# A change to a kernel

A Trainium2 kernel in raw Bass. Each change is traced through the code before it is run; then its result is given, and at the end why.

## The inputs

From the reference program:

~~~python
kernel_name = 'mk_adaln_d2_jaxref_r8_8990a8'
~~~

The reference program's inputs, by name, type and shape:

~~~text
L0_attn_hidden_states: float32 [4, 1024, 128]
L0_attn_Wq: float32 [128, 1024]
L0_attn_Wk: float32 [128, 256]
L0_attn_Wv: float32 [128, 256]
L0_attn_Wo: float32 [1024, 128]
L0_ffn_gate_w: float32 [8, 128]
L0_ffn_w1: float32 [8, 128, 352]
L0_ffn_w2: float32 [8, 176, 128]
L0_c: float32 [4, 128]
L0_wmod: float32 [128, 768]
L1_attn_W_in: float32 [128, 256]
L1_attn_conv_w: float32 [128, 1, 4]
L1_attn_conv_b: float32 [128]
L1_attn_W_xproj: float32 [128, 33]
L1_attn_log_A: float32 [128, 16]
L1_attn_D_param: float32 [128]
L1_attn_W_out: float32 [128, 128]
L1_ffn_router_w: float32 [128, 8]
L1_ffn_w1: float32 [8, 128, 512]
L1_ffn_w2: float32 [8, 512, 128]
L1_ffn_bias: float32 [1, 1, 128]
L1_c: float32 [4, 128]
L1_wmod: float32 [128, 768]
~~~

## The kernel

This version passes the check below. Parts that the changes do not touch are left out, as marked.

~~~python
from contextlib import ExitStack
import numpy as np
import concourse.bass as bass
from concourse import mybir
F32 = mybir.dt.float32
F32R = mybir.dt.float32r
BF16 = mybir.dt.bfloat16
ALU = mybir.AluOpType
ACT = mybir.ActivationFunctionType
AX = mybir.AxisListType.X
P = 128
BATCH, SEQ, HID = 4, 1024, 128
TOK = BATCH * SEQ
TILES = TOK // P
TPB = SEQ // P
BANK = 512
H, HKV, D = 16, 4, 64
E0, F0 = 8, 176
E1, F1 = 8, 512
NST = 16
TAPS = 4
CAPACITY = TOK // E1
THETA = 10000.0
EPS = 1e-5
NEG = -1e30
class Count:
    def __init__(self, sem):
        self.sem, self.value = sem, 0
class Queues:
    ENGINES = ("tensor", "vector", "scalar", "gpsimd", "sync")
    def __init__(self, nc, ctx):
        self.nc, self.ctx = nc, ctx
        self.todo = {e: [] for e in self.ENGINES}
        self.counts = {}
        self.met = {}
    def count(self, name):
        if name not in self.counts:
            self.counts[name] = Count(self.ctx.enter_context(self.nc.semaphore(name)))
        return self.counts[name]
    def put(self, engine, issue, wait=(), signal=None, step=1):
        todo = self.todo[engine]
        for name, value in wait:
            if self.met.get((engine, name), 0) < value:
                self.met[engine, name] = value
                todo.append((None, self.counts[name].sem, value))
        if signal is None:
            todo.append((issue, None, 0))
            return None
        count = self.count(signal)
        count.value += step
        todo.append((issue, count.sem, step))
        return signal, count.value
    def pe(self, issue, wait=(), signal=None):
        return self.put("tensor", issue, wait, signal)
    def dve(self, issue, wait=(), signal=None):
        return self.put("vector", issue, wait, signal)
    def act(self, issue, wait=(), signal=None):
        return self.put("scalar", issue, wait, signal)
    def pool(self, issue, wait=(), signal=None):
        return self.put("gpsimd", issue, wait, signal)
    def dma(self, out, in_, signal, wait=(), engine="sync"):
        if in_.dtype == F32R:
            out, in_ = out.bitcast(F32), in_.bitcast(F32)
        return self.put(engine, lambda e: e.dma_start(out, in_), wait, signal, 16)
    def run(self):
        todo, self.todo = self.todo, {e: [] for e in self.ENGINES}
        def emit(e, items):
            for issue, sem, n in items:
                if issue is None:
                    e.wait_ge(sem, n)
                elif sem is None:
                    issue(e)
                else:
                    issue(e).then_inc(sem, n)
        with self.nc.Block() as block:
            for name in self.ENGINES:
                if todo[name]:
                    def body(e, items=todo[name]):
                        emit(e, items)
                    {"tensor": block.tensor, "vector": block.vector, "scalar": block.scalar,
                     "gpsimd": block.gpsimd, "sync": block.sync}[name](body)
def modulation(q, nc, layer, c_t, wmod, mod_t, gate_bc):
    with ExitStack() as ctx:
        ct = ctx.enter_context(nc.sbuf_tensor(f"ct{layer}", [P, BATCH], F32))
        sct = ctx.enter_context(nc.sbuf_tensor(f"sct{layer}", [P, BATCH], F32))
        wm = ctx.enter_context(nc.sbuf_tensor(f"wm{layer}", [P, 6 * HID], F32))
        sign = ctx.enter_context(nc.sbuf_tensor(f"sign{layer}", [P, BATCH, HID], F32))
        size = ctx.enter_context(nc.sbuf_tensor(f"size{layer}", [P, BATCH, HID], F32))
        ps_col = ctx.enter_context(nc.psum_tensor(f"ps_col{layer}", [P, 6, BATCH], F32))
        ps_row = [ctx.enter_context(nc.psum_tensor(f"ps_row{layer}{w}", [P, BATCH, HID], F32)) for w in range(2)]
        in_c = q.dma(ct[:, :], c_t, "mod_in")
        in_w = q.dma(wm[:, :], wmod, "mod_in")
        got_c = q.act(lambda e: e.activation(sct[:, :], ct[:, :], ACT.Silu), [in_w], "mod_silu")
        for j in range(6):
            cols = q.pe(lambda e, j=j: e.matmul(ps_col[:, j, :], wm[:, j * HID:(j + 1) * HID], sct[:, :],
                                                start=True, stop=True), [got_c, in_w], "mod_pe")
        t = q.dve(lambda e: e.tensor_copy(mod_t[:, :, :], ps_col[:, :, :]), [cols], "mod_dve")
        for j in (1, 4):
            q.dve(lambda e, j=j: e.tensor_scalar(mod_t[:, j, :], ps_col[:, j, :], 1.0, None, ALU.add), [t], "mod_dve")
        for w, j in enumerate((2, 5)):
            for b in range(BATCH):
                rows = q.pe(lambda e, w=w, j=j, b=b: e.matmul(
                    ps_row[w][:, b, :], sct[:, b:b + 1].to_broadcast([P, P]), wm[:, j * HID:(j + 1) * HID],
                    start=True, stop=True), (), "mod_pe")
            t = q.dve(lambda e, w=w: e.tensor_scalar(sign[:, :, :], ps_row[w][:, :, :], 0.0, 2.0, ALU.is_ge, ALU.mult),
                      [rows, t], "mod_dve")
            t = q.dve(lambda e: e.tensor_scalar(sign[:, :, :], sign[:, :, :], -1.0, None, ALU.add), [t], "mod_dve")
            t = q.dve(lambda e, w=w: e.tensor_tensor(size[:, :, :], ps_row[w][:, :, :], sign[:, :, :], ALU.mult),
                      [t], "mod_dve")
            t = q.dve(lambda e, w=w: e.scalar_tensor_tensor(gate_bc[w][:, :, :], size[:, :, :], 0.25, sign[:, :, :],
                                                            ALU.max, ALU.mult), [t], "mod_dve")
        q.run()
def layernorm_t(q, nc, name, x, mod_t, shift, scale, h_t, ident, eps):
    with ExitStack() as ctx:
        stats = ctx.enter_context(nc.sbuf_tensor(f"stats{name}", [P, TILES, 6], F32))
        mv = ctx.enter_context(nc.sbuf_tensor(f"mv{name}", [P, TILES, 2], F32))
        std = ctx.enter_context(nc.sbuf_tensor(f"std{name}", [P, TILES], F32))
        rstd = ctx.enter_context(nc.sbuf_tensor(f"rstd{name}", [P, TILES], F32))
        nmr = ctx.enter_context(nc.sbuf_tensor(f"nmr{name}", [P, TILES], F32))
        xn = ctx.enter_context(nc.sbuf_tensor(f"xn{name}", [P, TILES, HID], F32))
        ps = [ctx.enter_context(nc.psum_tensor(f"ps_ln{name}{i}", [P, BANK], F32)) for i in range(4)]
        for i in range(TILES):
            t = q.dve(lambda e, i=i: e.bn_stats(stats[:, i, :], x[:, i, :]), (), "ln_stats")
        for i in range(TILES):
            t = q.dve(lambda e, i=i: e.bn_aggr(mv[:, i, :], stats[:, i, :]), [t], "ln_stats")
        t_std = q.act(lambda e: e.activation(std[:, :], mv[:, :, 1], ACT.Sqrt, bias=eps[:, 0:1]), [t], "ln_std")
        t = q.dve(lambda e: e.reciprocal(rstd[:, :], std[:, :]), [t_std], "ln_stats")
        t = q.dve(lambda e: e.scalar_tensor_tensor(nmr[:, :], mv[:, :, 0], -1.0, rstd[:, :], ALU.mult, ALU.mult),
                  [t], "ln_stats")
        free = [None] * 4
        for i in range(TILES):
            put = q.dve if i % 2 else q.pool
            t_n = put(lambda e, i=i: e.tensor_scalar(xn[:, i, :], x[:, i, :], rstd[:, i:i + 1], nmr[:, i:i + 1],
                                                     ALU.mult, ALU.add), [t], "ln_norm_dve" if i % 2 else "ln_norm_pool")
            n = i // 4
            w = [t_n] + ([free[n % 4]] if i % 4 == 0 and free[n % 4] else [])
            t_t = q.pe(lambda e, i=i, n=n: e.transpose(ps[n % 4][:, (i % 4) * P:(i % 4 + 1) * P], xn[:, i, :],
                                                       ident[:, :]), w, "ln_tr")
            if i % 4 == 3:
                b = i // TPB
                cols = slice(n * BANK, (n + 1) * BANK)
                if n % 2:
                    free[n % 4] = q.dve(lambda e, n=n, b=b, cols=cols: e.tensor_scalar(
                        h_t[:, cols], ps[n % 4][:, :], mod_t[:, scale, b:b + 1], mod_t[:, shift, b:b + 1],
                        ALU.mult, ALU.add), [t_t], "ln_out_dve")
                else:
                    free[n % 4] = q.act(lambda e, n=n, b=b, cols=cols: e.activation(
                        h_t[:, cols], ps[n % 4][:, :], ACT.Identity, bias=mod_t[:, shift, b:b + 1],
                        scale=mod_t[:, scale, b:b + 1]), [t_t], "ln_out_act")
        q.run()
def attention(q, nc, a, h_t, gate_bc, ident, ident_b):
    G = H // HKV
    NPAIR = G // 2
    NQB = SEQ // P
    NCH = SEQ // BANK
    x = h_t[:, :].rearrange("p (t n) -> p t n", n=HID)
    with ExitStack() as ctx:
        def sb(name, shape, dt=F32):
            return ctx.enter_context(nc.sbuf_tensor(name, shape, dt))
        def pb(name, shape):
            return ctx.enter_context(nc.psum_tensor(name, shape, F32))
# ... lines 162 to 210 left out
        state = {"at": 0, "m_free": [], "o_free": [], "v_done": {}}
        def take(n):
            if state["at"] + n > 4:
                state["at"] = 0
            i = state["at"]
            state["at"] = (i + n) % 4
            return range(i, i + n), ring[:, i * BANK:(i + n) * BANK], sum((ring_free[j] for j in range(i, i + n)), [])
        def release(banks, tokens):
            for j in banks:
                ring_free[j] = tokens
# ... lines 221 to 224 left out
        def project(g):
# ... lines 226 to 228 left out
            def begin_v():
# ... lines 230 to 238 left out
                state["v_done"][g] = t
            def begin(weights, c):
                n = state["rotations"] = state.get("rotations", -1) + 1
                i = n % 2
                banks, ps, free = take(1)
                cols = slice(b * SEQ + c * BANK, b * SEQ + (c + 1) * BANK)
                cc = slice(c * BANK, (c + 1) * BANK)
                t = q.pe(lambda e: e.matmul(ps, weights, h_t[:, cols], start=True, stop=True), [loaded] + free, "proj_pe")
                old = state.get(("split", i), [])
                q.dve(lambda e: e.tensor_tensor(rot[i][:, :], ps, cos[:, cc], ALU.mult), [t] + old, "rot_dve")
                t = q.dve(lambda e: e.stream_shuffle(other[i][:, :], ps, [k ^ 1 for k in range(32)]), (), "rot_dve")
                release(banks, [t])
                t = q.pool(lambda e: e.tensor_tensor(other[i][:, :], other[i][:, :], sin[:, cc], ALU.mult), [t], "rot_pool")
                t = q.pool(lambda e: e.tensor_tensor(rot[i][:, :], rot[i][:, :], other[i][:, :], ALU.add), [t], "rot_pool")
                return i, t
            def begin_k(c):
                begun.append((split_k, c, *begin(wk[:, kv, :, :], c)))
            def begin_q(pair, c):
                w0 = (kv * NPAIR + pair) * P
                begun.append((split_q(pair), c, *begin(wq[:, w0:w0 + P], c)))
# ... lines 259 to 272 left out
            def split_q(pair):
                def run(c, i, t):
                    cc = slice(c * BANK, (c + 1) * BANK)
                    hi = []
                    for odd in range(2):
                        lo = D if odd else 0
                        h = 2 * pair + odd
                        t_hi = q.dve(lambda e, lo=lo, h=h: e.tensor_copy(x1[buf][lo:lo + D, h, cc], rot[i][lo:lo + D, :]),
                                     [t] + x_free.get((g - 2, pair), []), "q_split")
                        hi.append(t_hi)
                        ready_x[g, h, c] = q.dma(x2[buf][lo:lo + D, h, cc], x1[buf][lo:lo + D, h, cc],
                                                 f"x2_q{buf}", [t_hi, consts] + x_free.get((g - 2, pair), []))
                    for odd in range(2):
                        lo, far = (D, 0) if odd else (0, D)
                        h = 2 * pair + odd
                        t = q.dve(lambda e, lo=lo, far=far, h=h: e.tensor_tensor(
                            x1[buf][far:far + D, h, cc], rot[i][lo:lo + D, :], x1[buf][lo:lo + D, h, cc].bitcast(F32),
                            ALU.subtract), [hi[odd]], "q_split")
                        ready_x[g, h] = [t]
                    state["split", i] = [t]
                return run
            def split():
                f, c, i, t = begun.pop(0)
                f(c, i, t)
            def both(f, *args):
                def run():
                    f(*args)
                    if len(begun) > 1:
                        split()
                return run
# ... lines 303 to 306 left out
        def first_pass(g):
# ... lines 308 to 310 left out
            def exp_of(i):
                banks, ps, n, col, t_m = waiting.pop(0)
                t_e = q.act(lambda e: e.activation(ps[:, 0:n], ps[:, 0:n], ACT.Exp, bias=neg_m[buf][:, col:col + 1],
                                                   accum_out=row_l[buf][:, col:col + 1]), [t_m], "s1_exp")
                release(banks, [t_e])
                state["last_exp"] = t_e
            def unit(h, qb):
                def run():
                    n = (qb + 1) * P
                    banks, ps, free = take(-(-n // BANK))
                    col = h * NQB + qb
                    qs = slice(qb * P, (qb + 1) * P)
                    first = True
                    for c0 in range(0, n, BANK):
                        c1 = min(c0 + BANK, n)
                        diag = c1 == n
                        q.pe(lambda e, c0=c0, c1=c1: e.matmul(ps[:, c0:c1], x1[buf][:, h, qs], k1[g % 3][:, c0:c1],
                                                              start=True, stop=False),
                             (ready_k[g] + ready_x[g, h] + free) if first else ())
                        q.pe(lambda e, c0=c0, c1=c1, diag=diag: e.matmul(
                            ps[:, c0:c1], x1[buf][:, h, qs], kl_dup[:, c0:c1], start=False, stop=not diag))
                        first = False
                    t = q.pe(lambda e: e.matmul(ps[:, n - P:n], ident_b[:, :], mask_b[:, 0, :], start=False, stop=True),
                             [t_mask], "s1_pe")
                    t_m = q.dve(lambda e: e.tensor_reduce(neg_m[buf][:, col:col + 1], ps[:, 0:n], AX, ALU.max, negate=True),
                                [t] + state.get(("lse_free", g - 2), []), "s1_max")
                    a_done[g] = [t]
                    waiting.append((banks, ps, n, col, t_m))
                    if len(waiting) > 1:
                        exp_of(0)
# ... lines 341 to 368 left out
        def second_pass(g):
# ... lines 370 to 380 left out
            def product():
                (pair, c, kb, off, _, last), t_p, n = pending.pop(0)
                w = BANK - off
                for odd in range(2):
                    wait = [t_p[odd]] + ([state["v_done"][g]] + state["o_free"] if kb == 0 else [])
                    t = q.pe(lambda e, odd=odd: e.matmul(
                        ps_o[odd * D:(odd + 1) * D, off:BANK], v[buf][:, kb, :],
# ... lines 388 to 395 left out
            def step(item):
                def run():
                    pair, c, kb, off, diag, last = item
                    w = BANK - off
                    q0 = c * BANK + off
                    n = state.setdefault("steps", 0)
                    state["steps"] += 1
                    tokens = []
                    for odd in range(2):
                        h = 2 * pair + odd
                        ks = slice(kb * P, (kb + 1) * P)
                        wait = state.get(("s_free", odd), []) + state["rows", buf] + [ready_x[g, G - 1, NCH - 1]]
                        q.pe(lambda e, odd=odd, h=h, ks=ks: e.matmul(
                            ps_s[odd][:, 0:w], k1[g % 3][:, ks], x1[buf][:, h, q0:q0 + w], start=True, stop=False), wait)
                        t = q.pe(lambda e, odd=odd, h=h, ks=ks: e.matmul(
                            ps_s[odd][:, 0:w], k2[g % 3][odd][:, ks], x2[buf][:, h, q0:q0 + w], start=False, stop=not diag),
                            (), None if diag else "s2_pe")
                        if diag:
                            t = q.pe(lambda e, odd=odd: e.matmul(ps_s[odd][:, 0:P], ident_b[:, :], mask_b[:, 1, :],
                                                                 start=False, stop=True), (), "s2_pe")
                        t = q.act(lambda e, odd=odd: e.activation(prob[2 * (n % 2) + odd][:, 0:w], ps_s[odd][:, 0:w],
                                                                  ACT.Exp), [t] + state.get(("prob", n % 2), []), "s2_exp")
                        state["s_free", odd] = [t]
                        tokens.append(t)
                    x_free[g, pair] = [("s2_pe", q.counts["s2_pe"].value)]
                    if pending:
                        product()
                    pending.append((item, tokens, n))
# ... lines 424 to 429 left out
        def output(b):
            x_in = q.dma(x[:, b * TPB:(b + 1) * TPB, :], a["x"][b].rearrange("(t p) n -> p t n", p=P), f"x_again{b % 2}",
                         [h_done[b]])
            for n in range(TPB // 4):
# ... lines 434 to 442 left out
                t_s = q.dve(lambda e, b=b: e.tensor_tensor(
                    scaled[:, :, :], ps_m[:, :].rearrange("p (j n) -> p j n", j=4),
                    gate_bc[:, b:b + 1, :].to_broadcast([P, 4, HID]), ALU.mult), [t] + state.get("res", []), "wo_scale")
                state["m_free"] = [t_s]
                state["res"] = [q.pool(lambda e, tile=tile: e.tensor_tensor(
                    x[:, tile:tile + 4, :], x[:, tile:tile + 4, :], scaled[:, :, :], ALU.add), [t_s, x_in], "wo_add")]
            state["wo_pe"] = [t]
        h_done = {}
        groups = BATCH * HKV
        order = []
        def spread(steps, start):
            total = sum(cost for cost, _ in steps)
            used = 0.0
            for cost, step in steps:
                order.append((start + used / total, step))
                used += cost
            return total
        for g in range(groups):
            def projected(g=g):
                h_done[g // HKV] = ("proj_pe", q.counts["proj_pe"].value)
            turn = project(g)
            before_pair_1 = sum(cost for cost, _ in turn[:2 * NCH])
            total = spread(turn + [(0.0, projected)] + first_pass(g), g)
            lag = before_pair_1 / total
            spread(second_pass(g), g + 1 + lag - 1e-6)
        for _, step in sorted(order, key=lambda item: item[0]):
            step()
        q.run()
def route(q, nc, name, ctx, h_t, gate, loaded, iota, tri, capacity):
    NE = 8
    shape = [P, TILES, NE]
    combine = ctx.enter_context(nc.sbuf_tensor(f"combine{name}", shape, F32))
    with ExitStack() as own:
        def sb(n, s=shape):
            return own.enter_context(nc.sbuf_tensor(f"{n}{name}", s, F32))
        ps = own.enter_context(nc.psum_tensor(f"ps_route{name}", shape, F32))
        prob, tmp, cand = sb("r_prob"), sb("r_tmp"), sb("r_cand")
        mask = [sb("r_mask0"), sb("r_mask1")]
        top = [sb("r_top0", [P, TILES]), sb("r_top1", [P, TILES])]
        red = sb("r_red", [P, TILES])
        for i in range(TILES):
            t = q.pe(lambda e, i=i: e.matmul(ps[:, i, :], h_t[:, i * P:(i + 1) * P], gate[:, :], start=True, stop=True),
                     [loaded], "route_pe")
        chain = [t]
        def dve(f):
            chain[0] = q.dve(f, [chain[0]], "route_dve")
        def over(v):
            return v[:, :].rearrange("p (t o) -> p t o", o=1).to_broadcast(shape)
        io = iota[:, :].rearrange("p (o n) -> p o n", o=1).to_broadcast(shape)
        dve(lambda e: e.tensor_reduce(red[:, :], ps[:, :, :], AX, ALU.max))
        dve(lambda e: e.tensor_tensor(tmp[:, :, :], ps[:, :, :], over(red), ALU.subtract))
        chain[0] = q.act(lambda e: e.activation(tmp[:, :, :], tmp[:, :, :], ACT.Exp), [chain[0]], "route_exp")
        dve(lambda e: e.tensor_reduce(red[:, :], tmp[:, :, :], AX, ALU.add))
        dve(lambda e: e.reciprocal(red[:, :], red[:, :]))
        dve(lambda e: e.tensor_tensor(prob[:, :, :], tmp[:, :, :], over(red), ALU.mult))
        dve(lambda e: e.tensor_copy(tmp[:, :, :], prob[:, :, :]))
        for k in range(2):
            m, tp = mask[k], top[k]
            dve(lambda e, tp=tp: e.tensor_reduce(tp[:, :], tmp[:, :, :], AX, ALU.max))
            dve(lambda e, tp=tp: e.tensor_tensor(cand[:, :, :], tmp[:, :, :], over(tp), ALU.is_equal))
            dve(lambda e: e.tensor_scalar(cand[:, :, :], cand[:, :, :], -float(NE), float(NE), ALU.mult, ALU.add))
            dve(lambda e: e.tensor_tensor(cand[:, :, :], cand[:, :, :], io, ALU.add))
            dve(lambda e: e.tensor_reduce(red[:, :], cand[:, :, :], AX, ALU.min))
            dve(lambda e, m=m: e.tensor_tensor(m[:, :, :], io, over(red), ALU.is_equal))
            if k == 0:
                dve(lambda e, m=m: e.scalar_tensor_tensor(tmp[:, :, :], m[:, :, :], -2.0, tmp[:, :, :], ALU.mult, ALU.add))
        if capacity is None:
            dve(lambda e: e.tensor_tensor(red[:, :], top[0][:, :], top[1][:, :], ALU.add))
            dve(lambda e: e.tensor_scalar(red[:, :], red[:, :], 1e-20, None, ALU.add))
            dve(lambda e: e.reciprocal(red[:, :], red[:, :]))
            for k in range(2):
                dve(lambda e, k=k: e.tensor_tensor(top[k][:, :], top[k][:, :], red[:, :], ALU.mult))
        else:
            ones = sb("r_ones", [P, P])
            t_one = q.pool(lambda e: e.memset(ones[:, :], 1.0), (), "route_pool")
            ps_rank = own.enter_context(nc.psum_tensor(f"ps_rank{name}", shape, F32))
            ps_tot = own.enter_context(nc.psum_tensor(f"ps_tot{name}", shape, F32))
            run_a, run_b = sb("r_run_a"), sb("r_run_b")
            for k in range(2):
                t = q.pe(lambda e, k=k: e.matmul(ps_rank[:, :, :], tri[:, :], mask[k][:, :, :], start=True, stop=True),
                         [chain[0], t_one], "rank_pe")
                chain[0] = q.pe(lambda e, k=k: e.matmul(ps_tot[:, :, :], ones[:, :], mask[k][:, :, :], start=True, stop=True),
                                (), "rank_pe")
                dve(lambda e: e.memset(run_a[:, 0:1, :], 0.0))
                dve(lambda e: e.tensor_copy(run_a[:, 1:TILES, :], ps_tot[:, 0:TILES - 1, :]))
                src, dst = run_a, run_b
                s = 1
                while s < TILES:
                    dve(lambda e, s=s, src=src, dst=dst: e.tensor_copy(dst[:, 0:s, :], src[:, 0:s, :]))
                    dve(lambda e, s=s, src=src, dst=dst: e.tensor_tensor(
                        dst[:, s:TILES, :], src[:, s:TILES, :], src[:, 0:TILES - s, :], ALU.add))
                    src, dst = dst, src
                    s *= 2
                dve(lambda e, src=src: e.tensor_tensor(src[:, :, :], src[:, :, :], ps_rank[:, :, :], ALU.add))
                dve(lambda e, src=src, k=k: e.scalar_tensor_tensor(mask[k][:, :, :], src[:, :, :], float(capacity),
                                                                   mask[k][:, :, :], ALU.is_lt, ALU.mult))
        dve(lambda e: e.tensor_tensor(tmp[:, :, :], mask[0][:, :, :], over(top[0]), ALU.mult))
        dve(lambda e: e.tensor_tensor(cand[:, :, :], mask[1][:, :, :], over(top[1]), ALU.mult))
        dve(lambda e: e.tensor_tensor(combine[:, :, :], tmp[:, :, :], cand[:, :, :], ALU.add))
        q.run()
    return combine
def experts(q, nc, name, x, h_t, combine, gate_bc, up, down, fp, gated, bias_bc):
    NE = 8
    NCHUNK = TOK // BANK
    NF = 2 if gated else 4
    with ExitStack() as ctx:
        def sb(n, s):
            return ctx.enter_context(nc.sbuf_tensor(f"{n}{name}", s, F32))
        hid = [sb(f"hid{i}", [fp, NF, BANK]) for i in range(2)]
        silu = [sb(f"silu{i}", [fp, BANK]) for i in range(2)]
        acc = [sb(f"acc{i}", [P, 4, HID]) for i in range(2)]
        part = [sb(f"part{i}", [P, 4, HID]) for i in range(2)]
        ps_up = [ctx.enter_context(nc.psum_tensor(f"ps_up{name}{i}", [P, 2, BANK], F32)) for i in range(3)]
        ps_dn = [ctx.enter_context(nc.psum_tensor(f"ps_dn{name}{i}", [P, 4, HID], F32)) for i in range(2)]
        up_free, dn_free = [[], [], []], [[], []]
        hid_free, part_free, silu_free = [[], []], [[], []], [[], []]
        acc_done = {}
        units = [(n, e) for n in range(NCHUNK) for e in range(NE)]
        made = {}
        def up_stage(k):
            n, e = units[k]
            cols = slice(n * BANK, (n + 1) * BANK)
            for j in range(2):
                r = (2 * k + j) % 3
# ... lines 567 to 584 left out
        def down_stage(k):
            n, e = units[k]
            ps = ps_dn[k % 2]
            for i in range(4):
                for f in range(NF):
                    t = q.pe(lambda en, i=i, f=f: en.matmul(ps[:, i, :], hid[k % 2][:, f, i * P:(i + 1) * P], down(e, f),
                                                            start=f == 0, stop=f == NF - 1),
                             [made[k]] + dn_free[k % 2] if i == 0 and f == 0 else (), "dn_pe" if i == 3 and f == NF - 1 else None)
            hid_free[k % 2] = [t]
            w = combine[:, 4 * n:4 * n + 4, e:e + 1].to_broadcast([P, 4, HID])
            a = acc[n % 2]
            if e == 0:
                t = q.dve(lambda en: en.tensor_tensor(a[:, :, :], ps[:, :, :], w, ALU.mult),
                          [t] + acc_done.get(n - 2, []), "dn_dve")
                dn_free[k % 2] = [t]
                acc_done[n] = [t]
                return
            pt = part[k % 2]
            t = q.dve(lambda en: en.tensor_tensor(pt[:, :, :], ps[:, :, :], w, ALU.mult), [t] + part_free[k % 2], "dn_dve")
            dn_free[k % 2] = [t]
            t = q.pool(lambda en: en.tensor_tensor(a[:, :, :], a[:, :, :], pt[:, :, :], ALU.add),
                       [t] + acc_done[n], "dn_add")
            part_free[k % 2] = [t]
            acc_done[n] = [t]
            if e == NE - 1:
                b = n * 4 // TPB
                if bias_bc is not None:
                    t = q.pool(lambda en: en.tensor_tensor(a[:, :, :], a[:, :, :],
                                                           bias_bc[:, :, :].to_broadcast([P, 4, HID]), ALU.add),
                               [t], "dn_add")
                t = q.pool(lambda en: en.tensor_tensor(a[:, :, :], a[:, :, :], gate_bc[:, b:b + 1, :].to_broadcast([P, 4, HID]),
                                                       ALU.mult), [t], "dn_add")
                t = q.pool(lambda en: en.tensor_tensor(x[:, 4 * n:4 * n + 4, :], x[:, 4 * n:4 * n + 4, :], a[:, :, :], ALU.add),
                           [t], "dn_add")
                acc_done[n] = [t]
        for k in range(len(units)):
            up_stage(k)
            if k:
                down_stage(k - 1)
        down_stage(len(units) - 1)
        q.run()
def selective_scan(q, nc, a, x, h_t, gate_bc):
    FG = P // NST
    NG = HID // FG
    with ExitStack() as ctx:
        def sb(n, s=(P, SEQ), dt=F32):
            return ctx.enter_context(nc.sbuf_tensor(f"m_{n}", list(s), dt))
        def pb(n, s):
            return ctx.enter_context(nc.psum_tensor(f"m_{n}", s, F32))
        w_in, w_x, w_out = sb("w_in", (P, 2 * HID)), sb("w_x", (P, 2 * NST + 1)), sb("w_out", (P, HID))
# ... lines 635 to 669 left out
        nw = [0]
        def product(lhs, cols, wait):
            i = nw[0] % 2
            nw[0] += 1
            return i, q.pe(lambda e, i=i: e.matmul(ps_w[i][:, :], lhs, cols, start=True, stop=True),
                           wait + w_free[i], "mw_pe")
# ... lines 676 to 726 left out
        def groups(b):
            k = b % 2
            pend = []
            def gather(g, r, t_hc):
                for c in range(SEQ // BANK):
                    w0 = P - FG - FG * g
                    t = q.pe(lambda e, c=c: e.matmul(ps_y[c][:, :], fold[:, w0:w0 + P], hc[r][:, c * BANK:(c + 1) * BANK],
                                                     start=g == 0, stop=g == NG - 1),
                             [t_hc] + (old.get(("ysum", b - 1), []) if g == 0 else []), "my_pe")
                old["hc", r] = [t]
                return t
# ... lines 738 to 771 left out
            for n in range(TPB // 4):
# ... lines 773 to 779 left out
                t_s = q.dve(lambda e, i=i: e.tensor_tensor(
                    scaled[:, :, :], ps_w[i][:, :].rearrange("p (j n) -> p j n", j=4),
                    gate_bc[:, b:b + 1, :].to_broadcast([P, 4, HID]), ALU.mult), [t_o] + old.get("res", []), "mo_dve")
                w_free[i] = [t_s]
                tile = b * TPB + n * 4
                old["res"] = [q.pool(lambda e, tile=tile: e.tensor_tensor(
                    x[:, tile:tile + 4, :], x[:, tile:tile + 4, :], scaled[:, :, :], ALU.add), [t_s], "mo_add")]
        for _ in prepare(0):
            pass
        for b in range(BATCH):
            ahead = prepare(b + 1) if b + 1 < BATCH else iter(())
            for _ in groups(b):
                next(ahead, None)
                next(ahead, None)
            for _ in ahead:
                pass
        q.run()
def program(nc, a, out):
    with ExitStack() as ctx:
        q = Queues(nc, ctx)
        def sb(name, shape, dt=F32):
            return ctx.enter_context(nc.sbuf_tensor(name, shape, dt))
        ident, ident_b = sb("ident", [P, P]), sb("ident_b", [P, P], BF16)
        eps = sb("eps", [P, 1])
        first_h = sb("first_h", [P, TOK])
        mod_t = [sb(f"mod_t{i}", [P, 6, BATCH]) for i in range(2)]
        gates = [[sb(f"gate0{w}", [P, BATCH, HID]) for w in range(2)]]
        q.dma(ident[:, :], a["ident"], "in0")
        with nc.sbuf_tensor("x_in", [P, TILES, HID], F32) as x_in:
          t = q.dma(x_in[:, :, :], a["x"].rearrange("b (t p) n -> p (b t) n", p=P), "in0")
          q.dve(lambda e: e.tensor_copy(ident_b[:, :], ident[:, :]), [t], "c0")
          q.dve(lambda e: e.memset(eps[:, :], EPS), (), "c0")
          modulation(q, nc, 0, a["c_t0"], a["wmod0"], mod_t[0], gates[0])
          layernorm_t(q, nc, "0", x_in, mod_t[0], 0, 1, first_h, ident, eps)
        attention(q, nc, a, first_h, gates[0][0], ident, ident_b)
        x = first_h[:, :].rearrange("p (t n) -> p t n", n=HID)
        h_t = sb("h_t", [P, TOK])
        gates.append([sb(f"gate1{w}", [P, BATCH, HID]) for w in range(2)])
        modulation(q, nc, 1, a["c_t1"], a["wmod1"], mod_t[1], gates[1])
        layernorm_t(q, nc, "1", x, mod_t[0], 3, 4, h_t, ident, eps)
        with ExitStack() as own:
            w1 = own.enter_context(nc.sbuf_tensor("w1_0", [P, E0, 4, F0 // 2], F32))
            w2 = own.enter_context(nc.sbuf_tensor("w2_0", [F0 // 2, E0, 2, HID], F32))
            gate = own.enter_context(nc.sbuf_tensor("gate_0", [P, E0], F32))
            iota = own.enter_context(nc.sbuf_tensor("iota_0", [P, E0], F32))
            q.dma(gate[:, :], a["gate_w"], "in1")
            t = q.dma(iota[:, :], a["iota"], "in1")
            src = a["w1_0"].rearrange("e h (s c f) -> h e c s f", s=2, c=2)
            for e_ in range(E0):
                for c in range(2):
                    t = q.dma(w1[:, e_, 2 * c:2 * c + 2, :], src[:, e_, c, :, :], "in1")
            t = q.dma(w2[:, :, :, :], a["w2_0"].rearrange("e (c f) n -> f e c n", c=2), "in1")
            combine = route(q, nc, "0", own, h_t, gate, t, iota, None, None)
            experts(q, nc, "0", x, h_t, combine, gates[0][1], lambda e, j: w1[:, e, j, :], lambda e, f: w2[:, e, f, :],
                    F0 // 2, True, None)
        layernorm_t(q, nc, "2", x, mod_t[1], 0, 1, h_t, ident, eps)
        selective_scan(q, nc, a, x, h_t, gates[1][0])
        layernorm_t(q, nc, "3", x, mod_t[1], 3, 4, h_t, ident, eps)
        with ExitStack() as own:
            w1 = own.enter_context(nc.sbuf_tensor("w1_1", [P, E1, F1], F32))
            w2 = own.enter_context(nc.sbuf_tensor("w2_1", [P, E1, F1 // P, HID], F32))
            gate = own.enter_context(nc.sbuf_tensor("gate_1", [P, E1], F32))
            iota = own.enter_context(nc.sbuf_tensor("iota_1", [P, E1], F32))
            tri = own.enter_context(nc.sbuf_tensor("tri", [P, P], F32))
            bias = own.enter_context(nc.sbuf_tensor("bias", [P, 1, HID], F32))
            q.dma(gate[:, :], a["router_w"], "in2")
            q.dma(iota[:, :], a["iota"], "in2")
            q.dma(tri[:, :], a["tri"], "in2")
            q.dma(bias[:, :, :], a["bias"].to_broadcast([P, 1, HID]), "in2")
            q.dma(w1[:, :, :], a["w1_1"].rearrange("e h f -> h e f"), "in2")
            t = q.dma(w2[:, :, :, :], a["w2_1"].rearrange("e (c f) n -> f e c n", f=P), "in2")
            combine = route(q, nc, "1", own, h_t, gate, t, iota, tri, CAPACITY)
            experts(q, nc, "1", x, h_t, combine, gates[1][1], lambda e, j: w1[:, e, j * P:(j + 1) * P],
                    lambda e, f: w2[:, e, f, :], P, False, bias)
        t = q.dma(out.rearrange("b (t p) n -> p (b t) n", p=P), x[:, :, :], "out")
        q.put("sync", lambda e: e.nop(), [t])
        q.run()
def constants():
    inv = (1.0 / THETA ** (np.arange(0, D, 2, dtype=np.float32) / np.float32(D))).astype(np.float32)
    freqs = np.arange(SEQ, dtype=np.float32)[:, None] * inv[None, :]
    emb = np.concatenate([freqs, freqs], axis=-1)[:, 0::2].astype(np.float32)
    cos, sin = np.cos(emb).T, np.sin(emb).T
    cos = np.repeat(cos, 2, axis=0)
    sin = np.repeat(sin, 2, axis=0) * np.tile(np.array([-1.0, 1.0], np.float32), D // 2)[:, None]
    i = np.arange(P)
    later = (i[None, :] > i[:, None]).astype(np.float32)
    fg = P // NST
    j = np.arange(HID // fg * P)
    w = np.arange(2 * P - fg)
    return {
        "cos": np.tile(cos, (2, 1)).astype(np.float32),
        "sin": np.tile(sin, (2, 1)).astype(np.float32),
        "masks": np.stack([later * np.float32(NEG), later.T * np.float32(NEG)], axis=1).astype(np.float32),
        "ident": np.eye(P, dtype=np.float32),
        "tri": later,
        "iota": np.tile(np.arange(E0, dtype=np.float32), (P, 1)),
        "sel": (i[:, None] == j[None, :] // NST).astype(np.float32),
        "fold": (w[None, :] == P - fg + i[:, None] // NST).astype(np.float32),
    }
def kernel(**inputs):
    import concourse.bacc as bacc
    from concourse.bass_utils import run_bass_kernel_spmd
    arr = {k: np.asarray(v) for k, v in inputs.items()}
# ... lines 883 to 898 left out
    for name, value in fields.items():
        value = np.ascontiguousarray(value)
        arrays[f"in_{name}"] = value
        aps[name] = nc.dram_tensor(f"in_{name}", value.shape, mybir.dt.from_np(value.dtype), kind="ExternalInput").ap()
    out = nc.dram_tensor("out_x", (BATCH, SEQ, HID), F32, kind="ExternalOutput").ap()
# ... lines 904 to 907 left out
~~~

## The check

Each version is built for the chip and then run in the instruction-level simulator with its race detector on. The run must end, and the outputs must be finite and agree with the reference within bounds. A version can fail by a data race, a semaphore race, a deadlock, NaN or inf, wrong values, a read of memory that it has not written, or a refusal by the build. The simulator fills memory that was never written with NaN and refuses most reads of bytes that still belong to an earlier tile.

## Change 1, to the kernel above

~~~diff
--- before.py
+++ after.py
@@ -4,6 +4,7 @@
 from concourse import mybir
 F32 = mybir.dt.float32
 F32R = mybir.dt.float32r
+I32 = mybir.dt.int32
 BF16 = mybir.dt.bfloat16
 ALU = mybir.AluOpType
 ACT = mybir.ActivationFunctionType
@@ -79,7 +80,7 @@
                         emit(e, items)
                     {"tensor": block.tensor, "vector": block.vector, "scalar": block.scalar,
                      "gpsimd": block.gpsimd, "sync": block.sync}[name](body)
-def modulation(q, nc, layer, c_t, wmod, mod_t, gate_bc):
+def modulation(q, nc, layer, c_t, wmod, mod_t, gate_bc, rows_bc=None):
     with ExitStack() as ctx:
         ct = ctx.enter_context(nc.sbuf_tensor(f"ct{layer}", [P, BATCH], F32))
         sct = ctx.enter_context(nc.sbuf_tensor(f"sct{layer}", [P, BATCH], F32))
@@ -109,15 +110,23 @@
                       [t], "mod_dve")
             t = q.dve(lambda e, w=w: e.scalar_tensor_tensor(gate_bc[w][:, :, :], size[:, :, :], 0.25, sign[:, :, :],
                                                             ALU.max, ALU.mult), [t], "mod_dve")
+        if rows_bc is not None:
+            for w, j in enumerate((3, 4)):
+                for b in range(BATCH):
+                    rows = q.pe(lambda e, w=w, j=j, b=b: e.matmul(
+                        ps_row[w][:, b, :], sct[:, b:b + 1].to_broadcast([P, P]), wm[:, j * HID:(j + 1) * HID],
+                        start=True, stop=True), [t], "mod_pe")
+                q.dve(lambda e, w=w: e.tensor_scalar(rows_bc[w][:, :, :], ps_row[w][:, :, :], float(w), None, ALU.add),
+                      [rows], "mod_dve")
         q.run()
-def layernorm_t(q, nc, name, x, mod_t, shift, scale, h_t, ident, eps):
+def layernorm_t(q, nc, name, x, mod_t, shift, scale, h_t, ident, eps, rows_bc=None, h=None):
     with ExitStack() as ctx:
         stats = ctx.enter_context(nc.sbuf_tensor(f"stats{name}", [P, TILES, 6], F32))
         mv = ctx.enter_context(nc.sbuf_tensor(f"mv{name}", [P, TILES, 2], F32))
         std = ctx.enter_context(nc.sbuf_tensor(f"std{name}", [P, TILES], F32))
         rstd = ctx.enter_context(nc.sbuf_tensor(f"rstd{name}", [P, TILES], F32))
         nmr = ctx.enter_context(nc.sbuf_tensor(f"nmr{name}", [P, TILES], F32))
-        xn = ctx.enter_context(nc.sbuf_tensor(f"xn{name}", [P, TILES, HID], F32))
+        xn = h if h is not None else ctx.enter_context(nc.sbuf_tensor(f"xn{name}", [P, TILES, HID], F32))
         ps = [ctx.enter_context(nc.psum_tensor(f"ps_ln{name}{i}", [P, BANK], F32)) for i in range(4)]
         for i in range(TILES):
             t = q.dve(lambda e, i=i: e.bn_stats(stats[:, i, :], x[:, i, :]), (), "ln_stats")
@@ -133,13 +142,20 @@
             t_n = put(lambda e, i=i: e.tensor_scalar(xn[:, i, :], x[:, i, :], rstd[:, i:i + 1], nmr[:, i:i + 1],
                                                      ALU.mult, ALU.add), [t], "ln_norm_dve" if i % 2 else "ln_norm_pool")
             n = i // 4
+            if rows_bc is not None:
+                for op, r in ((ALU.mult, 1), (ALU.add, 0)):
+                    t_n = put(lambda e, i=i, op=op, r=r: e.tensor_tensor(xn[:, i, :], xn[:, i, :], rows_bc[r][:, i // TPB, :], op),
+                              [t_n], "ln_norm_dve" if i % 2 else "ln_norm_pool")
             w = [t_n] + ([free[n % 4]] if i % 4 == 0 and free[n % 4] else [])
             t_t = q.pe(lambda e, i=i, n=n: e.transpose(ps[n % 4][:, (i % 4) * P:(i % 4 + 1) * P], xn[:, i, :],
                                                        ident[:, :]), w, "ln_tr")
             if i % 4 == 3:
                 b = i // TPB
                 cols = slice(n * BANK, (n + 1) * BANK)
-                if n % 2:
+                if rows_bc is not None:
+                    free[n % 4] = q.act(lambda e, n=n, cols=cols: e.activation(h_t[:, cols], ps[n % 4][:, :], ACT.Copy),
+                                        [t_t], "ln_out_act")
+                elif n % 2:
                     free[n % 4] = q.dve(lambda e, n=n, b=b, cols=cols: e.tensor_scalar(
                         h_t[:, cols], ps[n % 4][:, :], mod_t[:, scale, b:b + 1], mod_t[:, shift, b:b + 1],
                         ALU.mult, ALU.add), [t_t], "ln_out_dve")
@@ -471,7 +487,11 @@
 def route(q, nc, name, ctx, h_t, gate, loaded, iota, tri, capacity):
     NE = 8
     shape = [P, TILES, NE]
-    combine = ctx.enter_context(nc.sbuf_tensor(f"combine{name}", shape, F32))
+    if capacity is None:
+        combine = ctx.enter_context(nc.sbuf_tensor(f"combine{name}", shape, F32))
+    else:
+        slot = ctx.enter_context(nc.sbuf_tensor("slot", [P, 2, TILES], I32))
+        weight = ctx.enter_context(nc.sbuf_tensor("weight", [P, 2, TILES], F32))
     with ExitStack() as own:
         def sb(n, s=shape):
             return own.enter_context(nc.sbuf_tensor(f"{n}{name}", s, F32))
@@ -534,8 +554,17 @@
                     src, dst = dst, src
                     s *= 2
                 dve(lambda e, src=src: e.tensor_tensor(src[:, :, :], src[:, :, :], ps_rank[:, :, :], ALU.add))
-                dve(lambda e, src=src, k=k: e.scalar_tensor_tensor(mask[k][:, :, :], src[:, :, :], float(capacity),
-                                                                   mask[k][:, :, :], ALU.is_lt, ALU.mult))
+                late = 2.0 * NE * capacity
+                dve(lambda e, src=src: e.tensor_scalar(tmp[:, :, :], src[:, :, :], float(capacity), late, ALU.is_ge, ALU.mult))
+                dve(lambda e, src=src: e.tensor_tensor(tmp[:, :, :], tmp[:, :, :], src[:, :, :], ALU.add))
+                dve(lambda e: e.scalar_tensor_tensor(tmp[:, :, :], io, float(capacity), tmp[:, :, :], ALU.mult, ALU.add))
+                dve(lambda e, k=k: e.scalar_tensor_tensor(tmp[:, :, :], tmp[:, :, :], float(k * NE * capacity), mask[k][:, :, :],
+                                                          ALU.add, ALU.mult))
+                dve(lambda e: e.tensor_reduce(red[:, :], tmp[:, :, :], AX, ALU.add))
+                dve(lambda e, k=k: e.tensor_copy(slot[:, k, :], red[:, :]))
+                dve(lambda e, k=k: e.tensor_copy(weight[:, k, :], top[k][:, :]))
+            q.run()
+            return slot, weight
         dve(lambda e: e.tensor_tensor(tmp[:, :, :], mask[0][:, :, :], over(top[0]), ALU.mult))
         dve(lambda e: e.tensor_tensor(cand[:, :, :], mask[1][:, :, :], over(top[1]), ALU.mult))
         dve(lambda e: e.tensor_tensor(combine[:, :, :], tmp[:, :, :], cand[:, :, :], ALU.add))
@@ -622,6 +651,119 @@
             if k:
                 down_stage(k - 1)
         down_stage(len(units) - 1)
+        q.run()
+def capacity_experts(q, nc, x, h, slot, weight, w1_in, w2, bias_bc, gate_bc, ident, slots_in, slots_out, out):
+    NE, NF = E1, F1 // P
+    NSLOT = 2 * NE * CAPACITY
+    SB = CAPACITY // P
+    with ExitStack() as ctx:
+        def sb(n, s, dt=F32):
+            return ctx.enter_context(nc.sbuf_tensor(f"c_{n}", s, dt))
+        got = sb("got", [P, 2, TILES, HID])
+        w_stage = [sb(f"w_stage{i}", [P, F1]) for i in range(2)]
+        w_hi, w_lo = ([sb(f"{n}{i}", [P, F1], F32R) for i in range(2)] for n in ("w_hi", "w_lo"))
+        rows = [sb(f"rows{i}", [P, SB, HID]) for i in range(2)]
+        xt_hi, xt_lo = ([sb(f"{n}{i}", [P, CAPACITY], F32R) for i in range(2)] for n in ("xt_hi", "xt_lo"))
+        hid = [sb(f"hid{i}", [P, NF, CAPACITY]) for i in range(2)]
+        res = [sb(f"res{i}", [P, SB, HID]) for i in range(2)]
+        acc = [sb(f"acc{i}", [P, 4, HID]) for i in range(2)]
+        ps_up = [ctx.enter_context(nc.psum_tensor(f"c_up{i}", [P, 2, BANK], F32)) for i in range(2)]
+        ps_tr = [ctx.enter_context(nc.psum_tensor(f"c_tr{i}", [P, BANK], F32)) for i in range(2)]
+        ps_dn = [ctx.enter_context(nc.psum_tensor(f"c_dn{i}", [P, SB, HID], F32)) for i in range(2)]
+        def scatter(k):
+            for i in range(TILES):
+                t = q.put("gpsimd", lambda e, i=i, k=k: e.indirect_dma_start(
+                    slots_in[:, :], bass.IndirectOffsetOnAxis(ap=slot[:, k, i:i + 1], axis=0), h[:, i, :], None,
+                    bounds_check=NSLOT - 1, oob_is_err=False), (), f"scatter{k}", 16)
+            return t
+        def gather(k, written):
+            for i in range(TILES):
+                n = k * TILES + i
+                yield i, q.put("gpsimd", lambda e, i=i, k=k: e.indirect_dma_start(
+                    got[:, k, i, :], None, slots_out[:, :], bass.IndirectOffsetOnAxis(ap=slot[:, k, i:i + 1], axis=0),
+                    bounds_check=NSLOT - 1, oob_is_err=False), written + [zeroed], f"gather{n % 8}", 16)
+        zeroed = q.dve(lambda e: e.memset(got[:, :, :, :], 0.0), (), "got_zero")
+        scattered = [scatter(0), scatter(1)]
+        free = {}
+        made = {}
+        def begin(n):
+            k, e_, i = n // NE, n % NE, n % 2
+            t_w = q.dma(w_stage[i][:, :], w1_in[e_], f"c_w{i}", free.get(("stage", i), []))
+            t_h = q.dve(lambda e: e.tensor_copy(w_hi[i][:, :], w_stage[i][:, :]), [t_w] + free.get(("up", i), []), "c_wsplit")
+            t_w = q.dve(lambda e: e.tensor_tensor(w_lo[i][:, :], w_stage[i][:, :], w_hi[i][:, :].bitcast(F32), ALU.subtract),
+                        [t_h], "c_wsplit")
+            free["stage", i] = [t_w]
+            t = q.dma(rows[i][:, :, :], slots_in[n * CAPACITY:(n + 1) * CAPACITY, :].rearrange("(s p) n -> p s n", p=P),
+                      f"c_rows{i}", [scattered[k]] + free.get(("rows", i), []))
+            for j in range(SB):
+                t_t = q.pe(lambda e, j=j: e.transpose(ps_tr[i][:, j * P:(j + 1) * P], rows[i][:, j, :], ident[:, :]),
+                           [t] + free.get(("tr", i), []) if j == 0 else (), "c_tr" if j == SB - 1 else None)
+            free["rows", i] = [t_t]
+            t = q.dve(lambda e: e.tensor_copy(xt_hi[i][:, :], ps_tr[i][:, :]), [t_t] + free.get(("up", i), []), "c_xsplit")
+            t = q.dve(lambda e: e.tensor_tensor(xt_lo[i][:, :], ps_tr[i][:, :], xt_hi[i][:, :].bitcast(F32), ALU.subtract),
+                      [t], "c_xsplit")
+            free["tr", i] = [t]
+            for j in range(NF // 2):
+                for m in range(2):
+                    f = slice((2 * j + m) * P, (2 * j + m + 1) * P)
+                    parts = ((w_hi, xt_hi), (w_hi, xt_lo), (w_lo, xt_hi))
+                    for p, (w, xx) in enumerate(parts):
+                        t_u = q.pe(lambda e, j=j, m=m, f=f, w=w, xx=xx, p=p: e.matmul(
+                            ps_up[j][:, m, :], w[i][:, f], xx[i][:, :], start=p == 0, stop=p == 2),
+                            [t, t_w] + free.get(("ps", j), []) if m == 0 and p == 0 else (),
+                            "c_up" if m == 1 and p == 2 else None)
+                t_g = q.act(lambda e, j=j: e.activation(hid[i][:, 2 * j:2 * j + 2, :], ps_up[j][:, :, :], ACT.Gelu_apprx_tanh),
+                            [t_u] + free.get(("hid", i), []), "c_gelu")
+                free["ps", j] = [t_g]
+            free["up", i] = [t_u]
+            made[n] = t_g
+        def end(n):
+            e_, i = n % NE, n % 2
+            for j in range(SB):
+                for f in range(NF):
+                    t = q.pe(lambda e, j=j, f=f: e.matmul(ps_dn[i][:, j, :], hid[i][:, f, j * P:(j + 1) * P], w2[:, e_, f, :],
+                                                          start=f == 0, stop=f == NF - 1),
+                             [made[n]] + free.get(("dn", i), []) if j == 0 and f == 0 else (),
+                             "c_dn" if j == SB - 1 and f == NF - 1 else None)
+            free["hid", i] = [t]
+            t = q.act(lambda e: e.activation(res[i][:, :, :], ps_dn[i][:, :, :], ACT.Copy), [t] + free.get(("res", i), []), "c_res")
+            free["dn", i] = [t]
+            t = q.dma(slots_out[n * CAPACITY:(n + 1) * CAPACITY, :].rearrange("(s p) n -> p s n", p=P), res[i][:, :, :],
+                      f"c_out{i}", [t])
+            free["res", i] = [t]
+        def results(k):
+            return free["res", 0] + free["res", 1]
+        for n in range(2 * NE):
+            begin(n)
+            if n:
+                end(n - 1)
+            if n == NE:
+                for _ in gather(0, results(0)):
+                    pass
+        end(2 * NE - 1)
+        state = {}
+        tokens = dict(gather(1, results(1)))
+        first = {i: (f"gather{i % 8}", 16 * (i // 8 + 1)) for i in range(TILES)}
+        def wide(v):
+            return v.rearrange("p (t o) -> p t o", o=1).to_broadcast([P, 4, HID])
+        def mix(m):
+            ts = slice(4 * m, 4 * m + 4)
+            a, b = acc[m % 2], m * 4 // TPB
+            t = q.dve(lambda e: e.tensor_tensor(a[:, :, :], got[:, 0, ts, :], wide(weight[:, 0, ts]), ALU.mult),
+                      [first[i] for i in range(4 * m, 4 * m + 4)] + state.get(m % 2, []), "c_mix")
+            t_1 = q.dve(lambda e: e.tensor_tensor(got[:, 1, ts, :], got[:, 1, ts, :], wide(weight[:, 1, ts]), ALU.mult),
+                        [tokens[i] for i in range(4 * m, 4 * m + 4)], "c_mix")
+            t = q.dve(lambda e: e.tensor_tensor(a[:, :, :], a[:, :, :], bias_bc[:, :, :].to_broadcast([P, 4, HID]), ALU.add),
+                      [t], "c_mix")
+            t = q.dve(lambda e: e.tensor_tensor(a[:, :, :], a[:, :, :], got[:, 1, ts, :], ALU.add), [t, t_1], "c_mix")
+            t = q.dve(lambda e: e.tensor_tensor(a[:, :, :], a[:, :, :], gate_bc[:, b:b + 1, :].to_broadcast([P, 4, HID]), ALU.mult),
+                      [t], "c_mix")
+            t = q.dve(lambda e: e.tensor_tensor(x[:, ts, :], x[:, ts, :], a[:, :, :], ALU.add), [t], "c_mix")
+            state[m % 2] = [t]
+            q.dma(out[b, (m * 4 % TPB) * P:(m * 4 % TPB + 4) * P, :].rearrange("(t p) n -> p t n", p=P), x[:, ts, :], "out", [t])
+        for m in range(TILES // 4):
+            mix(m)
+        q.put("sync", lambda e: e.nop(), [("out", q.counts["out"].value)])
         q.run()
 def selective_scan(q, nc, a, x, h_t, gate_bc):
     FG = P // NST
@@ -804,6 +946,13 @@
         first_h = sb("first_h", [P, TOK])
         mod_t = [sb(f"mod_t{i}", [P, 6, BATCH]) for i in range(2)]
         gates = [[sb(f"gate0{w}", [P, BATCH, HID]) for w in range(2)]]
+        slots_in = nc.dram_tensor("slots_in", (2 * E1 * CAPACITY, HID), F32, kind="Internal").ap()
+        slots_out = nc.dram_tensor("slots_out", (2 * E1 * CAPACITY, HID), F32, kind="Internal").ap()
+        with nc.sbuf_tensor("zeros", [P, 2 * E1 * CAPACITY // P, HID], F32) as zeros:
+            t = q.pool(lambda e: e.memset(zeros[:, :, :], 0.0), (), "zeros")
+            t = q.dma(slots_in.rearrange("(p s) n -> p s n", p=P), zeros[:, :, :], "slots_zero", [t])
+            q.put("sync", lambda e: e.nop(), [t])
+            q.run()
         q.dma(ident[:, :], a["ident"], "in0")
         with nc.sbuf_tensor("x_in", [P, TILES, HID], F32) as x_in:
           t = q.dma(x_in[:, :, :], a["x"].rearrange("b (t p) n -> p (b t) n", p=P), "in0")
@@ -815,7 +964,8 @@
         x = first_h[:, :].rearrange("p (t n) -> p t n", n=HID)
         h_t = sb("h_t", [P, TOK])
         gates.append([sb(f"gate1{w}", [P, BATCH, HID]) for w in range(2)])
-        modulation(q, nc, 1, a["c_t1"], a["wmod1"], mod_t[1], gates[1])
+        rows_bc = [sb(f"rows_bc{w}", [P, BATCH, HID]) for w in range(2)]
+        modulation(q, nc, 1, a["c_t1"], a["wmod1"], mod_t[1], gates[1], rows_bc)
         layernorm_t(q, nc, "1", x, mod_t[0], 3, 4, h_t, ident, eps)
         with ExitStack() as own:
             w1 = own.enter_context(nc.sbuf_tensor("w1_0", [P, E0, 4, F0 // 2], F32))
@@ -834,9 +984,8 @@
                     F0 // 2, True, None)
         layernorm_t(q, nc, "2", x, mod_t[1], 0, 1, h_t, ident, eps)
         selective_scan(q, nc, a, x, h_t, gates[1][0])
-        layernorm_t(q, nc, "3", x, mod_t[1], 3, 4, h_t, ident, eps)
         with ExitStack() as own:
-            w1 = own.enter_context(nc.sbuf_tensor("w1_1", [P, E1, F1], F32))
+            h = own.enter_context(nc.sbuf_tensor("h_nat", [P, TILES, HID], F32))
             w2 = own.enter_context(nc.sbuf_tensor("w2_1", [P, E1, F1 // P, HID], F32))
             gate = own.enter_context(nc.sbuf_tensor("gate_1", [P, E1], F32))
             iota = own.enter_context(nc.sbuf_tensor("iota_1", [P, E1], F32))
@@ -846,14 +995,10 @@
             q.dma(iota[:, :], a["iota"], "in2")
             q.dma(tri[:, :], a["tri"], "in2")
             q.dma(bias[:, :, :], a["bias"].to_broadcast([P, 1, HID]), "in2")
-            q.dma(w1[:, :, :], a["w1_1"].rearrange("e h f -> h e f"), "in2")
             t = q.dma(w2[:, :, :, :], a["w2_1"].rearrange("e (c f) n -> f e c n", f=P), "in2")
-            combine = route(q, nc, "1", own, h_t, gate, t, iota, tri, CAPACITY)
-            experts(q, nc, "1", x, h_t, combine, gates[1][1], lambda e, j: w1[:, e, j * P:(j + 1) * P],
-                    lambda e, f: w2[:, e, f, :], P, False, bias)
-        t = q.dma(out.rearrange("b (t p) n -> p (b t) n", p=P), x[:, :, :], "out")
-        q.put("sync", lambda e: e.nop(), [t])
-        q.run()
+            layernorm_t(q, nc, "3", x, mod_t[1], 3, 4, h_t, ident, eps, rows_bc, h)
+            slot, weight = route(q, nc, "1", own, h_t, gate, t, iota, tri, CAPACITY)
+            capacity_experts(q, nc, x, h, slot, weight, a["w1_1"], w2, bias, gates[1][1], ident, slots_in, slots_out, out)
 def constants():
     inv = (1.0 / THETA ** (np.arange(0, D, 2, dtype=np.float32) / np.float32(D))).astype(np.float32)
     freqs = np.arange(SEQ, dtype=np.float32)[:, None] * inv[None, :]
~~~

### Trace

1. Hunks in order.
 - `I32` is a new name.
 - `modulation` gains `rows_bc`: eight more matmuls into `ps_row[0..1]` and two DVE evacuations, on `mod_pe` and `mod_dve`.
 - `layernorm_t` gains `rows_bc` and `h`: two in-place `tensor_tensor` per tile, and an ACT `Copy` evacuation.
 - `route` with a capacity returns `slot` (int32) and `weight`.
 - `capacity_experts` is new: scatter to `slots_in`, 16 units, stores to `slots_out`, gathers, mix, output.
 - `program` adds two Internal DRAM tensors, a zero fill, `rows_bc`, and moves LN 3 inside `own`. `w1_1` and the old final store go away.

2. `modulation`. Are the rereads of `ps_row` safe? The new matmuls wait on `[t]`, the last gate DVE instruction, whose chain follows both `size` reads. Each evacuation waits on `rows`. The values are shift + 0 (j=3) and scale + 1 (j=4). The DVE reads `ps_row[0]` while PE writes the other tensor. Closed by `[t], "mod_pe"`.

3. `layernorm_t`, tile 0 on Pool: normalize, multiply by `rows_bc[1]`, add `rows_bc[0]`, each waiting on the previous `t_n`; only SBUF operands. The transpose waits on the last `t_n`. For n=4 the first transpose waits on `free[0]`, an ACT token. `rows_bc` was written in an earlier block. `x` is still read and untouched. The result is natural-layout `h` plus `h_t`, with the same formula.

4. `route` arithmetic. `CAPACITY` = 512, `late` = 2·8·512 = 8192. Expert 7, rank 511, k=1 gives 4096 + 3584 + 511 = 8191 = `NSLOT-1`. A rank of 512 gives at least 8704 at expert 0, k=0, hence out of bounds and dropped under `oob_is_err=False`. The mask and sum pick one expert; the values are exact in fp32 before the int32 copy. `tmp` and `red` are scratch by then, every DVE instruction waits on `chain[0]`, and `mask[1]` stays unmodified until its matmul.

5. Who writes DRAM before it is read? `slots_in` is zeroed by `slots_zero`, and `q.put("sync", lambda e: e.nop(), [t])` waits for all 16. 128 × 64 rows = 8192, the whole tensor. `slots_out` gets 16 × 512 = 8192 rows. `got` is set to zero, and each gather waits on `zeroed`, so dropped rows read zero. No unwritten bytes there.

6. Load tokens. The `in2` DMAs now issue in the LN 3 block; `route`'s PE waits on `loaded`, the full `in2` count, before any reader of gate, iota, tri, or `w2`. Bias is read one block later.

7. Space. `ps_up` takes 4 banks, `ps_tr` 2, `ps_dn` 2: exactly 8. SBUF in the new function is 32 + 4 + 8 + 4 + 8 + 16 + 4 + 4 = 80 KiB over about 79 KiB outside, well under the limit.

8. Units. n=0: `w_stage[0]` load, `w_hi`, `w_lo`; rows wait for `scatter0` at 32·16 = 512, the full count; four transposes; `xt_hi`, `xt_lo`; 12 fp32r matmuls, one bank per (j, m), started at p=0. n=2 reuses slot 0: the load waits on `c_wsplit`, the splits on `c_up`, the rows on `c_tr`, the PSUM on `c_gelu`, `hid` on `c_dn` of unit 0, set by `end(0)` during trip 1. n=15 follows the same path. Operands of each up matmul are all F32R, written as F32R by DVE.

9. `end(n)`: four groups share one `ps_dn` bank one after another, so a later start clears only bits of finished groups. `res[i]` waits on `c_out{i}`, so no two `c_out{i}` stores are in flight together. `results(0)` is 64 and 64 after `end(7)`. Sync order (load n, rows n, store n-1) never waits on something behind it; no deadlock found.

10. Scatter overlap. Do the scatters collide? In-bounds slots are unique within a k (rank within expert), and k splits the range at 4096. The k=0 rows reads stop at 4095 while scatter 1 may still write above. `gather(0)` reads below 4096 while units 8 and on store above. Actual bytes are disjoint; a detector that took the whole `slots_in[:, :]` would see more, which the printed lines do not decide.

11. Gather semaphores. `f"gather{n % 8}"` puts tiles 0, 8, 16, 24 of k=0 on `gather0`, then four of k=1: eight DMAs reaching 128. Each waits only on `written + [zeroed]`; none waits for the previous DMA on its semaphore. So is `first[0] = ("gather0", 16)` an identification of tile 0? All four k=0 gathers are issued back to back. The Trainium skill (DMA: Bandwidth & Descriptors) says that a DMA posts up to 16 separate increments from engines that finish independently, and that two in-flight DMAs sharing a semaphore can satisfy a wait before the earlier has landed. Eight engines finishing tiles 0 and 8 already give 16.

12. Does something earlier order the DVE after those gathers? `mix(0)` follows only `c_wsplit`/`c_xsplit` work of unit 15, which depends on PE, sync, and scatters, never on a gather. So the DVE wait for 16 has no other cover. The next wait, `tokens[0]` = 64 + 16 = 80, has the same defect: tiles 8, 16, 24 of k=1 are in flight behind tile 0, and the k=0 ones are not known to be complete. Only the last value, 128 for tiles 24 to 31, is a full count. Issue order on the Pool queue does not close it, since the same page states that nothing orders DMAs across engines.

13. Mix. The DVE chain waits on its own tokens; the `acc` reuse is covered by `state[m % 2]`. `first` at m ≥ 2 is already passed through the 80 wait. The output stores each follow their `x` write, and the final nop waits on the full `out` count, 8·16 = 128. Bias is added before the gate, as before.

14. Weighing. Arithmetic, space, initialization, and the unit pipeline close. The standing fault is the intermediate waits on `gather0..7`, which increments from several unordered DMAs can meet; it is in the code on every schedule, though a simulator that completes one queue in order might let it by. A data race on `got` would be its consequence, and the whole-tensor DRAM accesses are a lesser risk. The forecast is a semaphore race at the first `mix` waits.

Verdict before the run: it fails with a semaphore race (chance of passing: 36 in 100).

### Result

The version failed with a semaphore race.

~~~text
SemaphoreRace: DVE (I-19334) waits for semaphore $194 gather0 >= 16, which can be met by Pool (I-19763) (incremented it to 16) and also by Pool (I-19835) (incremented it to 64): on hardware the wait may pass after either.
~~~

## Trying a fix

Step 11 names it: DVE's `gather0` >= 16 is tile 0's token in `first`; Pool I-19763 brings 16, I-19835 (tile 24, k=0) brings 64. No wait orders them. Each gather must wait for its predecessor's full count; this one line serves all eight semaphores and keeps the per-tile waits.

~~~diff
--- before.py
+++ after.py
@@ -682,5 +682,6 @@
                 yield i, q.put("gpsimd", lambda e, i=i, k=k: e.indirect_dma_start(
                     got[:, k, i, :], None, slots_out[:, :], bass.IndirectOffsetOnAxis(ap=slot[:, k, i:i + 1], axis=0),
-                    bounds_check=NSLOT - 1, oob_is_err=False), written + [zeroed], f"gather{n % 8}", 16)
+                    bounds_check=NSLOT - 1, oob_is_err=False),
+                    written + [zeroed] + ([(f"gather{n % 8}", 16 * (n // 8))] if n >= 8 else []), f"gather{n % 8}", 16)
         zeroed = q.dve(lambda e: e.memset(got[:, :, :, :], 0.0), (), "got_zero")
         scattered = [scatter(0), scatter(1)]
~~~

Gather n = 8 now waits for 16, n = 32 for 64 and n = 56 for 112, so each later increment follows all those that a DVE wait counted. Eight gathers can remain in flight, and none waits on DVE's mix, so no cycle arises. Space and semaphore number stay equal. The remaining risk is a hidden fault: a DRAM conflict on whole-tensor indirect accesses, or a value error in the mix. Chance of passing: 82 in 100.

The patched version passed the check.

The run confirms that this single edit is enough for the check; the patched version was not run on a chip. It cures the fault: a gather's increments now follow those counted for its predecessors, so the DVE waits keep their meaning. "Each gather must wait" overstates it, since one semaphore per `k` with a wait for its total, as in `scatter`, would also do. Given up is the overlap of gathers that share a semaphore; up to eight stay in flight.

## Why change 1 failed

A wait for at least a count identifies a DMA only if every increment it did not count is ordered after the wait or after the increments it counted. Before the change nothing here needed that: the experts' results went from PSUM to the sum by compute instructions, with no DMA between.

A chip could be harmed too (not run). The Trainium skill's DMA page says that a DMA's 16 increments come from engines that finish independently, and that two in-flight DMAs on one semaphore can satisfy a wait before the earlier has landed. `mix` could then read rows of `got` still holding zeros.

The trace in hindsight. The forecast was right, by the real cause. Steps 11 and 12 decided it, and both hold.

Step 14's doubt, "might let it by", is settled: the checker reported it. Step 10's doubt about whole-tensor accesses is settled for this check: the patched version still passes `slots_in[:, :]` and `slots_out[:, :]` whole, and no race was reported. The decision rested on no left-out lines.

To carry over. When a change spreads several DMAs over shared semaphores, check that each wait asks for the total of all DMAs that may be in flight on that semaphore; an intermediate multiple of 16 identifies the DMAs that landed only where each later DMA is ordered behind that wait or behind the completion of the DMAs that it counts.
